# A change to a kernel

A Trainium2 kernel in raw Bass. Each change is traced through the code before it is run; then its result is given, and at the end why.

## The inputs

From the reference program:

~~~python
kernel_name = 'mk_seq_postln_d1_jaxref_r4_a4c088'
~~~

The reference program's inputs, by name, type and shape:

~~~text
L0_attn_hidden_states: float32 [2, 2048, 256]
L0_attn_w_qkv: float32 [1024, 256]
L0_attn_w_gated: float32 [512, 256]
L0_attn_w_proj: float32 [256, 512]
L0_attn_decay: float32 [8]
L0_ffn_w_gate: float32 [704, 256]
L0_ffn_w_up: float32 [704, 256]
L0_ffn_w_down: float32 [256, 704]
~~~

## The kernel

This version passes the check below. Parts that the changes do not touch are left out, as marked.

~~~python
from contextlib import ExitStack
import numpy as np
import concourse.bass as bass
from concourse import mybir
from concourse.alu_op_type import AluOpType as ALU
F32 = mybir.dt.float32
BF16 = mybir.dt.bfloat16
F32R = mybir.dt.float32r
U32 = mybir.dt.uint32
I32 = mybir.dt.int32
ACT = mybir.ActivationFunctionType
AX = mybir.AxisListType
P = 128
BATCH, SEQ, DM = 2, 2048, 256
QK, VD, HEADS = 256, 512, 8
DQ, DV = QK // HEADS, VD // HEADS
FF = 704
BLOCK = 16
KC = DM // P
CHUNKS = SEQ // P
TILES = BATCH * CHUNKS
PAIRS = QK // 2
GROUPS = 2
PER = HEADS // GROUPS
WIN = 2 * QK + 2 * VD
BANK = 512
GU = 2 * FF
GU_TILES = GU // P
VC = VD // P
# ... lines 30 to 50 left out
W4 = GU_TILES * DM + KC * FF
PIECE = W4 // PIECES
assert PIECE * PIECES == W4 and PIECE % BLOCK == 0
NORMS = HEADS + 1
ZEROED = 4
WARM = 5
LAG = 3
NORM_STEPS = 8
QUAD = 4
# ... lines 60 to 65 stand in the diff
            return ctx.enter_context(nc.sbuf_tensor(name, shape, dt))
        def psum(name, shape):
            return ctx.enter_context(nc.psum_tensor(name, shape, F32))
# ... lines 69 to 81 stand in the diff
        w4 = sb("w4", [P, W4])
        wgu_hi = sb("wgu_hi", [P, KC, GU], F32R)
        wgu_lo = sb("wgu_lo", [P, KC, GU], F32R)
        powers = sb("powers", [HEADS + 1, POW_PITCH])
        dcol = sb("dcol", [HEADS, 1])
        dq = sb("dq", [P, GROUPS, P])
        shared = sb("shared", [P, 7 * HEADS * P])
        def views(buffer, *shapes):
            parts, at = [], 0
            for shape in shapes:
                size = int(np.prod(shape))
                axes = "abc"[:len(shape)]
                dims = dict(zip(axes, shape))
                flat = buffer[:, at:at + size]
                parts.append(flat if len(shape) == 1 else flat.rearrange(f"p ({' '.join(axes)}) -> p {' '.join(axes)}", **dims))
# ... lines 97 to 103 stand in the diff
        xt = sb("xt", [P, 2, DM])
        tab = sb("tab", [P, 2, 2, PAIRS])
        qk_cos = sb("qk_cos", [P, 2, 2, PAIRS])
        qkT = sb("qkT", [P, 2 * GROUPS, P])
        qdT = sb("qdT", [P, GROUPS, P])
        kd = sb("kd", [P, QK])
        state = sb("state", [P, 2, GROUPS, DV])
        v_mean = sb("v_mean", [P, KC * HEADS])
# ... lines 112 to 115 left out
        squares = sb("squares", [P, VD])
        opened = sb("opened", [P, 2, VD])
        gatedT_hi = sb("gatedT_hi", [P, VC * P], F32R)
        gatedT_lo = sb("gatedT_lo", [P, VC * P], F32R)
        wproj_hi = sb("wproj_hi", [P, VC, DM], F32R)
        wproj_lo = sb("wproj_lo", [P, VC, DM], F32R)
        resid = sb("resid", [P, 2, DM])
        x1 = sb("x1", [P, TILES, DM])
        def quantiser(name, cols, bufs, **given):
            return {"amax": sb(name + "_amax", [P, cols // BLOCK]), "inv": sb(name + "_inv", [P, cols // BLOCK]),
                    "scale": sb(name + "_scale", [P, bufs, cols // BLOCK]),
# ... lines 127 to 130 left out
        x_fp4 = quantiser("x", 2 * DM, 1)
        x_steps = sb("x_steps", [P, TILES, DM], BF16)
        x_scales = sb("x_scales", [P, TILES, DM // BLOCK])
        to_state = 2 * (2 * QK + 3 * VD)
        silu, h, hq, _, h_unit, h_packed = views(
            shared, (FF,), (FF,), (2, FF), (to_state - 4 * FF,), (2, FF), (2, FF))
        h_steps, h_size = (h_packed[:, k].bitcast(BF16).rearrange("p (b k) -> p b k", k=FF) for k in range(2))
        (hT_hi, wdown_hi), (hT_lo, wdown_lo) = (
            views(w[:].rearrange("p c n -> p (c n)"), (2, FC * P), (FC, DM)) for w in (win_hi, win_lo))
# ... lines 140 to 147 left out
        ld_const, ld_proj, ld_w4, ld_decay = (sem(s) for s in ("ld_const", "ld_proj", "ld_w4", "ld_decay"))
        ld_win = [sem(f"ld_win{j}") for j in range(WIN // BANK)]
# ... lines 150 to 156 left out
        win_hi_ready, win_lo_ready = sem("win_hi_ready"), [sem(f"win_lo{j}_ready") for j in range(WIN // BANK)]
# ... lines 158 to 164 left out
        scores_done, ret_ready = sem("scores_done"), sem("ret_ready")
        qd_ready, kd_ready = sem("qd_ready"), sem("kd_ready")
        out_done, upd_done = sem("out_done"), sem("upd_done")
        state_summed, state_placed = sem("state_summed"), sem("state_placed")
        squared, opened_ready, heads_summed, resid_stats_done, resid_summed = (
            sem(s) for s in ("squared", "opened_ready", "heads_summed", "resid_stats_done", "resid_summed"))
        joint_step = sem("joint_step")
# ... lines 172 to 174 left out
        resid_done, x1_ready = sem("resid_done"), sem("x1_ready")
        w_turned, w_hi_ready, w_lo_ready = sem("w_turned"), sem("w_hi_ready"), sem("w_lo_ready")
# ... lines 177 to 184 left out
        pow_rows = bass.AP(tensor=pow_dram.tensor, offset=0, ap=[[POW_PITCH, HEADS + 1], [1, POW_PITCH]])
        flip = wgu_lo[:, 0, 0:(HEADS + 1) * P].bitcast(F32).rearrange("p (h t) -> p h t", t=P)
# ... lines 187 to 190 left out
        w4_gu = w4[:, 0:GU_TILES * DM].rearrange("p (r k) -> p r k", k=DM)
        w4_down = w4[:, GU_TILES * DM:W4].rearrange("p (r k) -> p r k", k=FF)
        raw, wproj = views(x1[:].rearrange("p t k -> p (t k)"), (KC, WIN), (VC, DM))
        GU_COLS = [(BANK * j, min(BANK, GU - BANK * j)) for j in range(3)]
        G1 = FF - BANK
        U1 = BANK - G1
        GU_GROUPS = [(c, r, min(4, GU_TILES - r)) for c in range(KC) for r in range(0, GU_TILES, 4)]
        W_GROUPS = len(GU_GROUPS) + FC // 2
# ... lines 199 to 204 stand in the diff
        spread = lambda t: t.unsqueeze(2).to_broadcast([P, t.shape[1], BLOCK])
        def need(eng, s, value):
            if not (isinstance(value, int) and value <= 0):
                eng.wait_ge(s, value)
# ... lines 209 to 222 left out
        def valid(n):
            return not isinstance(n, int) or 0 <= n < TILES
        def in_turn(n):
            return valid(n) and valid(n + LAG)
        def weights(n, part):
# ... lines 228 to 235 stand in the diff
            return [t for t in (n - 5, n - 4) if valid(t)]
        def columns(t, n):
            if not isinstance(n, int):
# ... lines 239 to 241 left out
        def width(n):
            return DM * len(tiles_of(n))
        def loads(n, b):
            return 16 * ((n - b) // 2 + 1) if isinstance(n, int) else 8 * (n - b) + 16
        block = ctx.enter_context(nc.Block())
        @block.sync
        def _(sp):
            def load_xf(c, b):
                n = 2 * c + b
                need(sp, x_hi_ready, n - 1)
                need(sp, x_lo_ready, n - 1)
                sp.dma_start(xf[:, b], xf_dram[c, b]).then_inc(ld_xf[b], 16)
            def load_xt(c, b):
                need(sp, resid_done, 2 * c + b - 1)
                sp.dma_start(xt[:, b], xt_dram[c, b]).then_inc(ld_xt[b], 16)
            def load_tab(c):
                need(sp, cos_done, 2 * c)
                need(sp, sin_done, 2 * c)
                sp.dma_start(tab[:], tab_dram[c]).then_inc(ld_tab, 16)
            sp.dma_start(dcol[:], decay.rearrange("(h a) -> h a", a=1)).then_inc(ld_decay, 16)
# ... lines 262 to 264 left out
            sp.dma_start(ident[:], eye).then_inc(ld_const, 16)
            sp.wait_ge(pow_step, POW_STEPS)
            sp.dma_start(pow_rows, powers[:]).then_inc(pow_saved, 16)
            sp.wait_ge(pow_saved, 16)
            sp.dma_start(flip, bass.AP(tensor=pow_dram.tensor, offset=1, ap=[[1, P], [POW_PITCH, HEADS + 1], [1, P]])).then_inc(ld_flip, 16)
            for j in range(PER):
                src = bass.AP(tensor=pow_dram.tensor, offset=j * POW_PITCH + P + 1,
                             ap=[[0, DQ], [PER * POW_PITCH, GROUPS], [1, P]])
# ... lines 273 to 279 stand in the diff
            def load_chunk(c):
                load_xf(c + 1, 0)
                load_xf(c + 1, 1)
# ... lines 283 to 286 left out
            with sp.Fori(2, CHUNKS - 1) as c:
# ... lines 288 to 291 left out
            def store(c, b):
                sp.wait_ge(out_ready, 2 * c + b + 1)
                sp.dma_start(out_dram[c, b], x1[:, 2 * c + b]).then_inc(stored[b], 16)
            with sp.Fori(0, CHUNKS - 1) as c:
                for b in range(2):
                    store(c, b)
            for b in range(2):
                sp.wait_ge(last_ready, b + 1)
                sp.dma_start(out_dram[CHUNKS - 1, b], x1[:, TILES - 2 + b]).then_inc(stored[b], 16)
            for b in range(2):
                sp.wait_ge(stored[b], 16 * CHUNKS)
        @block.scalar
        def _(act):
            for j in (1, 0, 2):
                cols = slice(BANK * j, BANK * (j + 1))
                act.dma_start(raw[:, :, cols], w_in.rearrange("(c p) n -> p c n", p=P)[:, :, cols]).then_inc(ld_win[j], 16)
            def split_x(n, b):
                act.wait_ge(ld_xf[b], loads(n, b))
                need(act, g_done, n - 1)
                act.activation(x_hi[:, b], xf[:, b], ACT.Copy).then_inc(x_hi_ready, 1)
            def copy_gatedT(n):
                act.wait_ge(gated_turned, n + 1)
                need(act, y_done, n)
                act.activation(gatedT_hi[:], turn[:], ACT.Copy).then_inc(gatedT_ready, 1)
            def round_x_from(n):
                act.wait_ge(x_fp4["step"], FP4_STEPS // 2 * (n - 2))
                part = x_fp4["rounder"][:, 0, 0:width(n)]
                act.activation(part, part, ACT.Copy, bias=ROUNDER_FROM, scale=ROUNDER_BY).then_inc(x_fp4["rounder_ready"], 2)
            def round_w_from(piece):
                act.wait_ge(w_fp4["step"], FP4_STEPS * (piece + 1))
                part = w_fp4["rounder"][:, 0]
                act.activation(part, part, ACT.Copy, bias=ROUNDER_FROM, scale=ROUNDER_BY).then_inc(w_fp4["rounder_ready"], 1)
            def size_h(n, b):
                act.wait_ge(h_fp4["step"], H_STEPS * (n + 1))
                act.activation(h_size[:, b], h_unit[:, b], ACT.Abs, scale=SIZE_BY).then_inc(h_fp4["rounder_ready"], 1)
            def copy_qkT(n):
                act.wait_ge(turned, n + 1)
                need(act, scores_done, n)
                need(act, qd_ready, n)
                act.activation(qkT[:].rearrange("p c t -> p (c t)"), turn[:], ACT.Copy).then_inc(qkT_ready, 1)
            def copy_v(n, b):
                act.wait_ge(v_done, n + 1)
                need(act, out_done, n - 1)
                act.activation(vs[:, b], proj[:, 1], ACT.Copy).then_inc(v_copied, 1)
            def open_gate(n, b):
                act.wait_ge(g_done, n + 1)
                need(act, opened_ready, n - 1)
                act.activation(gate[:, b], proj[:, 2], ACT.Silu).then_inc(gate_ready, 1)
# ... lines 340 to 346 stand in the diff
                need(act, gated_turned, n - 1)
                for k in range(HEADS):
                    cols = slice(DV * k, DV * (k + 1))
                    last = act.activation(gated[:, b, cols], opened[:, b, cols], ACT.Copy, scale=rstd[:, b, 1 + k:2 + k])
                last.then_inc(gated_ready, 1)
            def norm_x1(n):
                act.wait_ge(joint_ready, n)
                for row, t in enumerate((n - 5, n - 4)):
                    if valid(t):
                        act.activation(x1[:, t], resid[:, 1 - row], ACT.Identity, bias=shift[:, row], scale=rstd[:, row, 0:1]).then_inc(x1_ready, 1)
            def place_state(n, b):
                act.wait_ge(state_summed, n + 1)
# ... lines 359 to 365 stand in the diff
                    copy_qkT(n)
                if valid(n):
                    open_gate(n, b)
                if valid(n + 2) and not (isinstance(n, int) and n < 0):
                    split_x(n + 2, b)
                if in_turn(n - LAG):
                    copy_gatedT(n - LAG)
# ... lines 373 to 376 left out
                if carried(n - 1):
                    place_state(n - 1, 1 - b)
                if valid(n - 2):
                    normalise_heads(n - 2, b)
                if b == 1 and tiles_of(n - 1) and not (isinstance(n, int) and n == TILES - 1):
                    round_x_from(n - 1)
# ... lines 383 to 389 stand in the diff
                for group in weights(n, 1):
                    turn_weights(group)
                if b == 0 and tiles_of(n):
# ... lines 393 to 396 left out
            act.activation(squares[:, 0:1], moments[:, 0, 0:1], ACT.Silu)
            split_x(0, 0)
            for j in range(WIN // BANK):
                cols = slice(BANK * j, BANK * (j + 1))
# ... lines 401 to 403 left out
                act.activation(win_hi[:, :, cols], raw[:, :, cols], ACT.Copy).then_inc(win_hi_ready, 1)
            split_x(1, 1)
            def turn_weights(group):
                act.wait_ge(w_turned, group + 1)
                if group < len(GU_GROUPS):
                    c, r, m = GU_GROUPS[group]
                    act.activation(wgu_hi[:, c, P * r:P * (r + m)], turned_in(group)[:, 0:P * m], ACT.Copy).then_inc(w_hi_ready, 1)
# ... lines 411 to 413 left out
                old = DM if c + 2 == FC else BANK
                act.activation(wdown_hi[:, c:c + 2].rearrange("p c n -> p (c n)")[:, 0:old], src[:, 0:old], ACT.Copy).then_inc(w_hi_ready, 1)
                if old < BANK:
                    act.activation(wdown_hi[F_OLD:P, c + 1], src[F_OLD:P, old:BANK], ACT.Copy).then_inc(w_hi_ready, 1)
            def split_xq(n, b):
# ... lines 419 to 421 left out
                act.activation(xq_hi[:, b].rearrange("p c t -> p (c t)"), turn[:, 0:DM], ACT.Copy).then_inc(xq_hi_ready, 1)
# ... lines 423 to 427 left out
            def split_h(n, b):
                act.wait_ge(hT_done, n + 1)
                need(act, z_done, n - 1)
                act.activation(hT_hi[:, b], turned_h, ACT.Copy).then_inc(hT_hi_ready, 1)
            def norm_out(n, slot, ready):
                act.wait_ge(quad_ready, QUAD + ready)
                act.activation(x1[:, n], x1[:, n], ACT.Identity, bias=quad["shift"][:, slot:slot + 1], scale=quad["rstd"][:, slot:slot + 1]).then_inc(out_ready, 1)
            def norm_last_x1(n):
                act.wait_ge(quad_ready, QUAD)
                slot = n % QUAD
                act.activation(x1[:, n], x1[:, n], ACT.Identity, bias=quad["shift"][:, slot:slot + 1], scale=quad["rstd"][:, slot:slot + 1]).then_inc(x1_ready, 1)
# ... lines 439 to 484 left out
        def _(dve):
            dve.memset(state_bd[:], 0.0).then_inc(zeroed, 1)
            dve.memset(powers[:], 0.0).then_inc(zeroed, 1)
            dve.memset(state[:], 0.0).then_inc(zeroed, 1)
            dve.memset(moments[:], 1.0).then_inc(zeroed, 1)
            dve.memset(w_fp4["scale"][:], 0.0).then_inc(w_fp4["ready"], 1)
# ... lines 491 to 493 left out
            dve.tensor_copy(powers[0:HEADS, P + 1:P + 2], dcol[:]).then_inc(pow_step, 1)
# ... lines 495 to 508 left out
            def rotate_sum(n, b):
# ... lines 510 to 513 left out
                half = rot[:, b].rearrange("p (w h o e) -> p w h o e", w=2, h=HEADS, o=2)
                qk_sin = proj[:, 0].rearrange("p (w o j) -> p w o j", w=2, o=2)
                part = lambda t, o: t[:, :, o].rearrange("p w (h e) -> p w h e", h=HEADS)
                dve.tensor_tensor(half[:, :, :, 0], part(qk_cos, 0), part(qk_sin, 1), ALU.subtract)
                dve.tensor_tensor(half[:, :, :, 1], part(qk_cos, 1), part(qk_sin, 0), ALU.add).then_inc(rot_ready, 1)
            def decay_q(n):
                dve.wait_ge(qkT_ready, n + 1)
                if isinstance(n, int) and n == 0:
                    dve.wait_ge(ld_dq, 16 * PER)
                need(dve, out_done, n)
                dve.tensor_tensor(qdT[:].rearrange("p g t -> p (g t)"), turn[:, 0:GROUPS * P],
                                  dq[:].rearrange("p g t -> p (g t)"), ALU.mult).then_inc(qd_ready, 1)
            def decay_scores(n):
                dve.wait_ge(scores_done, n + 1)
                if isinstance(n, int) and n == 0:
                    dve.wait_ge(mask_ready, 1)
                need(dve, out_done, n)
                dve.tensor_tensor(ret[:].rearrange("p (j g) t -> p j (g t)", g=GROUPS), row_scores,
                                  dmask[:].rearrange("p (j g) t -> p j (g t)", g=GROUPS), ALU.mult).then_inc(ret_ready, 1)
            def add_resid(n, b):
# ... lines 534 to 540 stand in the diff
            def apply_gate(n, b):
# ... lines 542 to 548 stand in the diff
                dve.wait_ge(squared, n + 1)
                dve.tensor_reduce(moments[:, b, 2:2 + HEADS], head_cols(squares[:]), AX.X, ALU.add).then_inc(heads_summed, 1)
            def resid_moments(n, b):
                dve.bn_aggr(moments[:, b, 0:2], stats[:]).then_inc(resid_summed, 1)
            def add_last_resid(n, b):
                dve.wait_ge(y_done, n + 1)
                dve.wait_ge(ld_xt[b], loads(n, b))
                dve.tensor_tensor(x1[:, n], y, xt[:, b], ALU.add).then_inc(resid_done, 1)
            def last_stats(n):
                dve.wait_ge(resid_done, n + 1)
                dve.bn_stats(stats2[:, n % QUAD], x1[:, n]).then_inc(resid_stats_done, 1)
            def sum_state(n, b):
                dve.wait_ge(upd_done, n + 1)
                need(dve, state_placed, n - 1)
                need(dve, state_summed, n)
                for g in range(GROUPS):
                    last = dve.scalar_tensor_tensor(state[:, b, g], state[:, b, g], dq[:, g, P - 1:P], upd[:, g], ALU.mult, ALU.add)
                last.then_inc(state_summed, 1)
            def joint_done(n):
                return NORM_STEPS // 2 * (n - 2)
            def columns_of(n, t):
                return t if valid(n - 2) else t[:, :, 0:1]
            def joint_var(n):
                if valid(n - 2):
                    dve.wait_ge(heads_summed, n)
                need(dve, resid_summed, n - 3 if not isinstance(n, int) else min(n - 3, TILES))
                dve.tensor_scalar(columns_of(n, var[:]), columns_of(n, moments[:, :, 1:1 + NORMS]), EPS, None, ALU.add).then_inc(joint_step, 1)
            def joint_guess(n):
                dve.wait_ge(joint_step, joint_done(n) + 1)
                dve.tensor_scalar(columns_of(n, root[:]).bitcast(I32), columns_of(n, var[:]).bitcast(I32), -0.5, float(ROOT_GUESS),
                                  ALU.mult, ALU.add).then_inc(joint_step, 1)
            def joint_square(n):
                dve.wait_ge(joint_step, joint_done(n) + 2)
                y = columns_of(n, root[:])
                dve.tensor_tensor(columns_of(n, rsq[:]), y, y, ALU.mult).then_inc(joint_step, 1)
            def joint_product(n):
                dve.wait_ge(joint_step, joint_done(n) + 3)
                dve.scalar_tensor_tensor(columns_of(n, rsq[:]), columns_of(n, rsq[:]), -ROOT_K, columns_of(n, var[:]),
                                         ALU.mult, ALU.mult).then_inc(joint_step, 1)
            def joint_fine(n):
                dve.wait_ge(joint_step, joint_done(n) + 4)
                dve.scalar_tensor_tensor(columns_of(n, fine[:]), columns_of(n, rsq[:]), ROOT_C, columns_of(n, root[:]),
                                         ALU.add, ALU.mult).then_inc(joint_step, 1)
            def joint_fine_square(n):
                dve.wait_ge(joint_step, joint_done(n) + 5)
                z = columns_of(n, fine[:])
                dve.tensor_tensor(columns_of(n, rsq[:]), z, z, ALU.mult).then_inc(joint_step, 1)
            def joint_fine_product(n):
                dve.wait_ge(joint_step, joint_done(n) + 6)
                dve.tensor_tensor(columns_of(n, rsq[:]), columns_of(n, rsq[:]), columns_of(n, var[:]), ALU.mult).then_inc(joint_step, 1)
            def joint_poly(n):
                dve.wait_ge(joint_step, joint_done(n) + 7)
                g = columns_of(n, rsq[:])
                dve.scalar_tensor_tensor(columns_of(n, poly[:]), g, ROOT_1, g, ALU.add, ALU.mult).then_inc(joint_step, 1)
            def joint_root(n):
                dve.wait_ge(joint_step, joint_done(n) + 8)
                need(dve, gated_ready, n - 2 if not isinstance(n, int) else min(n - 2, TILES))
                need(dve, x1_ready, n - 5)
                dve.scalar_tensor_tensor(columns_of(n, rstd[:]), columns_of(n, poly[:]), ROOT_2, columns_of(n, fine[:]),
                                         ALU.add, ALU.mult).then_inc(rstd_ready, 2)
# ... lines 609 to 611 left out
            def x_max(n):
                dve.wait_ge(x1_ready, n - 3 if not isinstance(n, int) else min(n - 3, TILES))
                at = slice(0, width(n) // BLOCK)
                dve.tensor_reduce(x_fp4["amax"][:, at], over_blocks(columns(x1_flat, n)), AX.X, ALU.max, apply_absolute_value=True).then_inc(
# ... lines 616 to 618 left out
            def x_scale(n):
                at = slice(0, width(n) // BLOCK)
# ... lines 621 to 624 left out
            def x_inverse(n):
                at = slice(0, width(n) // BLOCK)
                dve.wait_ge(x_fp4["step"], x_done(n) + 2)
                dve.reciprocal(x_fp4["inv"][:, at], x_fp4["inv"][:, at]).then_inc(x_fp4["step"], 1)
# ... lines 629 to 641 left out
            def w_scale(piece):
                dve.wait_ge(w_fp4["ready"], piece + 1)
                dve.wait_ge(w_fp4["step"], FP4_STEPS * piece + 1)
                dve.tensor_scalar(w_fp4["scale"][:, 0], w_fp4["amax"][:], 1.0 / FP4_MAX, SCALE_MIN, ALU.mult, ALU.max)
# ... lines 646 to 659 left out
            def h_scale(n, b):
                need(dve, h_fp4["ready"], n - 1)
                dve.wait_ge(h_fp4["step"], H_STEPS * n + 1)
                dve.tensor_scalar(h_fp4["scale"][:, b], h_fp4["amax"][:], 1.0 / FP4_MAX, SCALE_MIN, ALU.mult, ALU.max)
# ... lines 664 to 668 left out
            def h_shift(n, b):
                dve.wait_ge(h_fp4["rounder_ready"], n + 1)
                dve.scalar_tensor_tensor(h_unit[:, b], h_size[:, b], SIZE_FROM, h_unit[:, b], ALU.max, ALU.add).then_inc(h_shifted, 1)
            def h_round(n, b):
                need(dve, h_fp4["ready"], n - 1)
                dve.wait_ge(h_shifted, n + 1)
                dve.scalar_tensor_tensor(h_steps[:, b], h_size[:, b], SIZE_FROM, h_unit[:, b], ALU.max, ALU.subtract).then_inc(h_fp4["rounded"], 1)
            def body(n, b, piece):
                joint, x, w = b == 0 and valid(n - 2), b == 1 and bool(tiles_of(n - 1)), piece is not None
# ... lines 678 to 683 stand in the diff
                    w_scale(piece)
                if x:
# ... lines 686 to 710 stand in the diff
                    joint_shift(n)
                if x and not (isinstance(n, int) and n == TILES - 1):
                    x_unit(n - 1)
                    x_exponent(n - 1)
# ... lines 715 to 723 left out
                if in_turn(n - LAG):
                    add_resid(n - LAG, 1 - b)
                    resid_stats(n - LAG, 1 - b)
                if valid(n):
                    sum_squares(n, b)
                if in_turn(n - LAG):
                    resid_moments(n - LAG, b)
                if b == 0 and tiles_of(n):
                    x_max(n)
                if isinstance(n, int) and n == -1:
                    dve.wait_ge(mask_turned, 1)
                    dve.tensor_copy(dmask[:].rearrange("p (j g) t -> p g j t", g=GROUPS),
                                    score.rearrange("p g (j t) -> p g j t", t=P)).then_inc(mask_ready, 1)
                if isinstance(n, int) and n == 0:
                    dve.wait_ge(wproj_hi_ready, 1)
                    dve.tensor_tensor(wproj_lo[:], wproj, wproj_hi[:].bitcast(F32), ALU.subtract).then_inc(wproj_lo_ready, 1)
                if isinstance(n, int) and n == 2 * LOOP_FROM - 1:
# ... lines 741 to 743 left out
            v_cols = raw[:, :, BANK:BANK + VD].rearrange("p c (h v) -> p c h v", v=DV)
# ... lines 745 to 750 left out
            dve.tensor_reduce(per_head, v_cols, AX.X, ALU.add).then_inc(v_mean_ready, 1)
# ... lines 752 to 780 left out
            def add_out(n, b):
                dve.wait_ge(z_done, n + 1)
                if isinstance(n, int) and n == 0:
                    dve.wait_ge(x1_ready, TILES - LAG)
                dve.tensor_tensor(x1[:, n], z_of(b), x1[:, n], ALU.add).then_inc(resid2_done, 1)
            def out_stats(n, slot):
                dve.wait_ge(resid2_done, n + 1)
                dve.bn_stats(stats2[:, slot], x1[:, n]).then_inc(stats2_done, 1)
# ... lines 789 to 798 left out
            def quad_var(done, slots):
                at = among(slots)
                dve.wait_ge(quad_step, done + 3)
                dve.tensor_scalar(quad["var"][:, at], moments2[:, at, 1], EPS, None, ALU.add).then_inc(quad_step, 1)
            def quad_guess(done, slots):
                at = among(slots)
                dve.wait_ge(quad_step, done + 4)
                dve.tensor_scalar(quad["root"][:, at].bitcast(I32), quad["var"][:, at].bitcast(I32), -0.5, float(ROOT_GUESS),
                                  ALU.mult, ALU.add).then_inc(quad_step, 1)
            def quad_square(done, slots):
                at = among(slots)
                dve.wait_ge(quad_step, done + 5)
                dve.tensor_tensor(quad["rsq"][:, at], quad["root"][:, at], quad["root"][:, at], ALU.mult).then_inc(quad_step, 1)
            def quad_product(done, slots):
                at = among(slots)
                dve.wait_ge(quad_step, done + 6)
                dve.scalar_tensor_tensor(quad["rsq"][:, at], quad["rsq"][:, at], -ROOT_K, quad["var"][:, at], ALU.mult, ALU.mult).then_inc(quad_step, 1)
            def quad_fine(done, slots):
                at = among(slots)
                dve.wait_ge(quad_step, done + 7)
                dve.scalar_tensor_tensor(quad["fine"][:, at], quad["rsq"][:, at], ROOT_C, quad["root"][:, at], ALU.add, ALU.mult).then_inc(quad_step, 1)
            def quad_fine_square(done, slots):
                at = among(slots)
                dve.wait_ge(quad_step, done + 8)
                dve.tensor_tensor(quad["rsq"][:, at], quad["fine"][:, at], quad["fine"][:, at], ALU.mult).then_inc(quad_step, 1)
            def quad_fine_product(done, slots):
                at = among(slots)
                dve.wait_ge(quad_step, done + 9)
                dve.tensor_tensor(quad["rsq"][:, at], quad["rsq"][:, at], quad["var"][:, at], ALU.mult).then_inc(quad_step, 1)
            def quad_poly(done, slots):
                at = among(slots)
                dve.wait_ge(quad_step, done + 10)
                dve.scalar_tensor_tensor(quad["poly"][:, at], quad["rsq"][:, at], ROOT_1, quad["rsq"][:, at], ALU.add, ALU.mult).then_inc(quad_step, 1)
            def quad_root(done, slots, first):
                at = among(slots)
# ... lines 834 to 838 left out
                dve.scalar_tensor_tensor(quad["rstd"][:, at], quad["poly"][:, at], ROOT_2, quad["fine"][:, at], ALU.add, ALU.mult).then_inc(quad_step, 1)
            def quad_shift(done, slots):
                at = among(slots)
                dve.wait_ge(quad_step, done + 12)
                dve.scalar_tensor_tensor(quad["shift"][:, at], moments2[:, at, 0], -1.0, quad["rstd"][:, at], ALU.mult, ALU.mult).then_inc(
# ... lines 844 to 866 left out
            def split_gated(n):
                dve.wait_ge(gatedT_ready, n + 1)
                need(dve, y_done, n)
                dve.tensor_tensor(gatedT_lo[:], turn[:], gatedT_hi[:].bitcast(F32), ALU.subtract).then_inc(gatedT_lo_ready, 1)
# ... lines 871 to 987 left out
            def norm_last(n, slot):
                dve.wait_ge(quad_ready, QUAD + TILES)
                dve.tensor_scalar(x1[:, n], x1[:, n], quad["rstd"][:, slot:slot + 1], quad["shift"][:, slot:slot + 1],
                                  ALU.mult, ALU.add).then_inc(last_ready, 1)
# ... lines 992 to 995 left out
            def rescale_h(n, b):
                dve.wait_ge(hT_done, n)
                dve.wait_ge(h_fp4["rounded"], n + 1)
                dve.tensor_tensor(over_blocks(hq[:, b]), over_blocks(h_steps[:, b]), spread(h_fp4["scale"][:, b]), ALU.mult).then_inc(h_fp4["ready"], 1)
            def joint_chain(n):
# ... lines 1001 to 1004 left out
                joint_fine(n)
                joint_fine_square(n)
# ... lines 1007 to 1010 left out
            def finish(n):
                if n == 0:
                    joint_chain(TILES)
                    split_gated(TILES - LAG)
            both_loops(dve, body, ffn_body, finish)
        @block.gpsimd
        def _(pool):
            def decay_k(n, b):
                pool.wait_ge(rot_ready, n + 1)
                need(pool, upd_done, n)
                if isinstance(n, int) and n == 0:
                    pool.wait_ge(mask_ready, 1)
                weight = dmask[:, :, P - 1].rearrange("p (j g) -> p g j", g=GROUPS)
                for g in range(GROUPS):
                    last = pool.tensor_tensor(kd[:, P * g:P * (g + 1)].rearrange("p (j d) -> p j d", d=DQ),
# ... lines 1026 to 1033 stand in the diff
                pool.wait_ge(x_fp4["step"], FP4_STEPS // 2 * (n - 4) + FP4_STEPS)
            def round_x1(n):
                round_up(n)
                round_down(n)
            def round_up(n):
                unit, rounder = (x_fp4[k][:, 0, 0:width(n)] for k in ("unit", "rounder"))
                pool.wait_ge(x_fp4["rounder_ready"], n - 2)
                pool.tensor_tensor(unit, unit, rounder, ALU.add).then_inc(x_fp4["rounded"], 2)
# ... lines 1042 to 1049 left out
            def round_w4(piece):
                unit, rounder = w_fp4["unit"][:, 0], w_fp4["rounder"][:, 0]
                pool.wait_ge(w_fp4["rounder_ready"], piece + 1)
                pool.tensor_tensor(unit, unit, rounder, ALU.add).then_inc(w_fp4["rounded"], 1)
                pool.wait_ge(w_fp4["rounded"], 2 * piece + 1)
                pool.tensor_tensor(unit, unit, rounder, ALU.subtract).then_inc(w_fp4["rounded"], 1)
                pool.wait_ge(w_fp4["rounded"], 2 * piece + 2)
                pool.tensor_tensor(over_blocks(w4[:, bass.ds(piece * PIECE, PIECE)]), over_blocks(unit), spread(w_fp4["scale"][:, 0]),
                                   ALU.mult).then_inc(w_fp4["ready"], 1)
            def body(n, b, piece):
# ... lines 1060 to 1067 stand in the diff
                    round_w4(piece)
                if b == 0 and tiles_of(n - 2):
                    behind_chain(n)
                    round_x1(n - 2)
            def split_win_gate():
                cols = slice(2 * BANK, WIN)
# ... lines 1074 to 1086 left out
            def rescale_h(n, b):
                need(pool, hT_done, n - 1)
                pool.wait_ge(h_fp4["rounded"], n + 1)
                pool.tensor_tensor(over_blocks(hq[:, b]), over_blocks(h_steps[:, b]), spread(h_fp4["scale"][:, b]), ALU.mult).then_inc(h_fp4["ready"], 1)
# ... lines 1091 to 1102 left out
            def normalise_last(n, b):
                pool.wait_ge(rstd_ready, n + 2 - b)
                pool.wait_ge(opened_ready, n + 1)
                pool.wait_ge(gated_turned, n - 1)
                pool.tensor_tensor(head_cols(gated[:, b]), head_cols(opened[:, b]),
                                   rstd[:, b, 1:1 + HEADS].unsqueeze(2).to_broadcast([P, HEADS, DV]), ALU.mult).then_inc(last_gated, 1)
# ... lines 1109 to 1114 left out
        def _(pe):
            def accumulate(dst, parts):
                for k, (lhs, rhs) in enumerate(parts):
                    last = pe.matmul(dst, lhs, rhs, start=k == 0, stop=k == len(parts) - 1)
                return last
            def wide(dst, lhs_hi, lhs_lo, rhs_hi, rhs_lo, cols):
                return accumulate(dst, [(lhs[:, c], rhs[:, c, cols]) for lhs, rhs in
                                        ((lhs_hi, rhs_hi), (lhs_hi, rhs_lo), (lhs_lo, rhs_hi)) for c in range(KC)])
            def project(n, b, part, done):
                if isinstance(n, int) and n == 0:
                    pe.wait_ge(win_lo_ready[part], 1)
                wide(proj[:, part], x_hi[:, b], x_lo[:, b], win_hi, win_lo, slice(BANK * part, BANK * (part + 1))).then_inc(done, 1)
# ... lines 1127 to 1130 left out
            def project_v(n, b):
                need(pe, v_copied, n)
                need(pe, ret_ready, n)
                project(n, b, 1, v_done)
            def project_gate(n, b):
                need(pe, gate_ready, n)
                need(pe, ret_ready, n)
                project(n, b, 2, g_done)
            def turn_qk(n, b):
                if isinstance(n, int) and n == 0:
                    pe.wait_ge(ld_const, 16)
                pe.wait_ge(rot_ready, n + 1)
                need(pe, gatedT_lo_ready, n - LAG)
                for m in range(2 * GROUPS):
                    last = pe.transpose(turn[:, P * m:P * (m + 1)], rot[:, b, P * m:P * (m + 1)], ident[:])
                last.then_inc(turned, 1)
            def scores(n):
                if isinstance(n, int) and n == 0:
                    pe.wait_ge(mask_ready, 1)
                pe.wait_ge(qkT_ready, n + 1)
# ... lines 1151 to 1156 stand in the diff
                        last = pe.matmul(row_scores[:, j, P * g:P * (g + 1)], qkT[rows, GROUPS + g], qkT[rows, g], start=True, stop=True)
                last.then_inc(scores_done, 1)
            def cross(n, b):
                pe.wait_ge(qd_ready, n + 1)
# ... lines 1161 to 1185 stand in the diff
                else:
                    pe.wait_ge(gated_ready, n + 1)
                if isinstance(n, int) and n >= TILES - LAG:
                    pe.wait_ge(xq_lo_ready, {TILES - 3: 1, TILES - 2: 3, TILES - 1: 4}[n])
                else:
                    pe.wait_ge(qd_ready, n + LAG + 1)
                for c in range(VC):
                    last = pe.transpose(turn[:, P * c:P * (c + 1)], gated[:, b, P * c:P * (c + 1)], ident[:])
                last.then_inc(gated_turned, 1)
            def project_out(n):
                pe.wait_ge(gatedT_lo_ready, n + 1)
# ... lines 1197 to 1204 stand in the diff
                    turn_qk(n, b)
                if valid(n + 1):
                    project_qk(n + 1, 1 - b)
                if valid(n):
                    scores(n)
                if in_turn(n - LAG):
                    turn_gated(n - LAG, 1 - b)
                if carried(n):
# ... lines 1213 to 1219 left out
                if isinstance(n, int) and n == -1:
# ... lines 1221 to 1225 left out
                if in_turn(n - LAG):
                    project_out(n - LAG)
# ... lines 1228 to 1231 left out
            def flip_mask():
                pe.wait_ge(ld_flip, 16)
                for g in range(GROUPS):
                    last = pe.matmul(score[:, g], flip[:, HEADS], flip[:, PER * g:PER * (g + 1)], start=True, stop=True)
# ... lines 1236 to 1242 stand in the diff
                    for left in (rot_ready, v_copied, gate_ready, ret_ready):
                        pe.wait_ge(left, TILES)
                need(pe, w_lo_ready, group - 2 if group < len(GU_GROUPS) else group - 1 if group == W_GROUPS - 1 else 0)
# ... lines 1246 to 1249 left out
                else:
                    c = 2 * (group - len(GU_GROUPS))
                    for m in range(2):
                        for r in range(KC):
                            last = pe.transpose(turned_in(group)[:, DM * m + P * r:DM * m + P * (r + 1)],
                                                w4_down[:, r, F_AT[c + m]:F_AT[c + m] + P], ident[:])
                last.then_inc(w_turned, 1)
            def gate_up(n, b, j):
                lo, width = GU_COLS[j]
                if j == 0:
                    pe.wait_ge(xq_lo_ready, n + 1)
                    if isinstance(n, int) and n == 0:
                        pe.wait_ge(w_lo_ready, len(GU_GROUPS))
                need(pe, silu_done[0] if j == 0 else h_done, n)
                wide(proj[:, j, 0:width], xq_hi[:, b], xq_lo[:, b], wgu_hi, wgu_lo, slice(lo, lo + width)).then_inc(gu_done[j], 1)
            def turn_h(n, b):
# ... lines 1266 to 1269 left out
                for c in range(FC):
                    last = pe.transpose(score[:, c // 4, P * (c % 4):P * (c % 4 + 1)], hq[:, b, F_AT[c]:F_AT[c] + P], ident[:])
                last.then_inc(hT_done, 1)
            def turn_xq(n, b):
                pe.wait_ge(xq_ready, n + 1)
                if n in (1, 3, 4):
                    pe.wait_ge(gatedT_lo_ready, TILES - LAG + {1: 1, 3: 2, 4: 3}[n])
# ... lines 1277 to 1280 left out
            def down(n, b):
                pe.wait_ge(hT_lo_ready, n + 1)
                need(pe, resid2_done, n - 1)
                if isinstance(n, int) and n == 1:
                    pe.wait_ge(resid_done, TILES)
# ... lines 1286 to 1313 left out
def xpos_tables():
# ... lines 1315 to 1319 left out
    scale = scale_vec[None, :] ** (pos[:, None].astype(np.float64) / 512.0)
    by = (scale * DQ ** -0.5, 1.0 / scale)
    return np.stack([np.stack([f(angle) * s for s in by], 1) for f in (np.cos, np.sin)], 1).astype(np.float32)
def kernel(L0_attn_hidden_states, L0_attn_w_qkv, L0_attn_w_gated, L0_attn_w_proj, L0_attn_decay,
# ... lines 1324 to 1328 left out
    rows = [wqkv[o + e:o + QK:2] for o in (0, QK) for e in (0, 1)] + [wqkv[2 * QK:], np.asarray(L0_attn_w_gated)]
# ... lines 1330 to 1348 left out
~~~

## The check

Each version is built for the chip and then run in the instruction-level simulator with its race detector on. The run must end, and the outputs must be finite and agree with the reference within bounds. A version can fail by a data race, a semaphore race, a deadlock, NaN or inf, wrong values, a read of memory that it has not written, or a refusal by the build. The simulator fills memory that was never written with NaN and refuses most reads of bytes that still belong to an earlier tile.

## Change 1, to the kernel above

~~~diff
--- before.py
+++ after.py
@@ -60,6 +60,9 @@
 QUAD_STEPS = 12
 def slot(h):
     return 2 * (h % PER) + h // PER
+def place(h):
+    g, j = divmod(h, PER)
+    return PER * (j // 2) + 2 * g + j % 2
 def retention_ffn(nc, x_tok, x_feat, w_in, w_proj, w_gu, w_down, decay, tables, eye, pow_dram, out):
     with ExitStack() as ctx:
         def sb(name, shape, dt=F32):
@@ -69,13 +72,12 @@
         def sem(name):
             return ctx.enter_context(nc.semaphore(name))
         turn = psum("turn", [P, BANK])
-        wide_banks = psum("wide_banks", [P, 5, BANK])
+        wide_banks = psum("wide_banks", [P, 7, BANK])
         proj, score = wide_banks[:, 0:3], wide_banks[:, 3:5]
         row_scores = wide_banks[:, 1:5, 0:GROUPS * P]
-        mixed = psum("mixed", [P, BANK])
-        upd_y = psum("upd_y", [P, GROUPS * DV + DM])
-        upd = upd_y[:, 0:GROUPS * DV].rearrange("p (g v) -> p g v", v=DV)
-        y = upd_y[:, GROUPS * DV:]
+        mixed = wide_banks[:, 5:7, DM:BANK]
+        y = score[:, 1, DM:BANK]
+        upd = wide_banks[:, 6, 0:GROUPS * DV].rearrange("p (g v) -> p g v", v=DV)
         ident = sb("ident", [P, P])
         win_hi = sb("win_hi", [P, KC, WIN], F32R)
         win_lo = sb("win_lo", [P, KC, WIN], F32R)
@@ -97,7 +99,7 @@
                 at += size
             return parts
         rot, vs, gate, gated, state_bd, ret, dmask = views(
-            shared, (2, 2 * QK), (2, VD), (2, VD), (2, VD), (2, GROUPS, PER * DV), (HEADS, P), (HEADS, P))
+            shared, (2, 2 * QK), (2, VD), (2, VD), (2, VD), (2, GROUPS, 2 * DV), (HEADS, P), (HEADS, P))
         xf = sb("xf", [P, 2, KC, P])
         x_hi = sb("x_hi", [P, 2, KC, P], F32R)
         x_lo = sb("x_lo", [P, 2, KC, P], F32R)
@@ -199,6 +201,7 @@
         W_PARTS = [range(0, 3), range(3, 5), range(5, len(GU_GROUPS))]
         flat = lambda t: t.rearrange("p g t -> p (g t)")
         turned_h, fresh_up = flat(score)[:, 0:FC * P], flat(proj[:, 1:3])[:, G1:G1 + FF]
+        halves = lambda t: t.rearrange("p (r c) -> p r c", r=2)
         head_cols = lambda t: t.rearrange("p (h v) -> p h v", v=DV)
         x1_flat, steps_flat, scales_flat = (t[:].rearrange("p t k -> p (t k)") for t in (x1, x_steps, x_scales))
         over_blocks = lambda t: t.rearrange("p (b e) -> p b e", e=BLOCK)
@@ -228,8 +231,10 @@
             return W_PARTS[part] if isinstance(n, int) and n == TILES - 1 else ()
         def turned_in(group):
             return proj[:, group % 3] if group < len(GU_GROUPS) else score[:, group % 2]
+        def y_of(n):
+            return wide_banks[:, 6, 0:DM] if isinstance(n, int) and n >= TILES - LAG else y
         def z_of(b):
-            return (y if b else mixed[:, 0:DM])
+            return wide_banks[:, 5 + b, 0:DM]
         def carried(n):
             return valid(n) and valid(n + BATCH)
         def tiles_of(n):
@@ -273,7 +278,8 @@
                 sp.dma_start(dq[DQ * j:DQ * (j + 1)], src).then_inc(ld_dq, 16)
             load_xf(1, 0)
             load_xf(1, 1)
-            sp.dma_start(wproj[:], w_proj.rearrange("(c p) n -> p c n", p=P)).then_inc(ld_proj, 16)
+            for r in range(2):
+                sp.dma_start(wproj[:, 2 * r:2 * r + 2], w_proj.rearrange("(g r p) n -> r p g n", g=GROUPS, p=P)[r]).then_inc(ld_proj, 16)
             sp.dma_start(w4_gu, w_gu.rearrange("(r p) k -> p r k", p=P)).then_inc(ld_w4, 16)
             sp.dma_start(w4_down, w_down.rearrange("(r p) k -> p r k", p=P)).then_inc(ld_w4, 16)
             load_tab(1)
@@ -340,7 +346,7 @@
             def square_heads(n):
                 act.wait_ge(out_done, n + 1)
                 need(act, heads_summed, n)
-                act.activation(squares[:], mixed[:], ACT.Square, scale=DV ** -0.5).then_inc(squared, 1)
+                act.activation(halves(squares[:]), mixed, ACT.Square, scale=DV ** -0.5).then_inc(squared, 1)
             def normalise_heads(n, b):
                 act.wait_ge(rstd_ready, n + 2 - b)
                 act.wait_ge(opened_ready, n + 1)
@@ -359,7 +365,7 @@
                 act.wait_ge(out_done, n + 1)
                 for j in range(PER):
                     rows = slice(DQ * j, DQ * (j + 1))
-                    last = act.activation(state_bd[rows, b, :, DV * j:DV * (j + 1)], state[rows, b], ACT.Copy)
+                    last = act.activation(state_bd[rows, b, :, DV * (j % 2):DV * (j % 2 + 1)], state[rows, b], ACT.Copy)
                 last.then_inc(state_placed, 1)
             def body(n, b, piece):
                 if valid(n):
@@ -383,7 +389,7 @@
                 if valid(n + 1):
                     copy_v(n + 1, 1 - b)
                 if isinstance(n, int) and n == 0:
-                    act.wait_ge(ld_proj, 16)
+                    act.wait_ge(ld_proj, 32)
                     act.activation(wproj_hi[:], wproj, ACT.Copy).then_inc(wproj_hi_ready, 1)
                 if valid(n):
                     square_heads(n)
@@ -534,7 +540,7 @@
                 dve.wait_ge(y_done, n + 1)
                 dve.wait_ge(ld_xt[b], loads(n, b))
                 need(dve, x1_ready, n - 1)
-                dve.tensor_tensor(resid[:, b], y, xt[:, b], ALU.add).then_inc(resid_done, 1)
+                dve.tensor_tensor(resid[:, b], y_of(n), xt[:, b], ALU.add).then_inc(resid_done, 1)
             def resid_stats(n, b):
                 dve.wait_ge(resid_done, n + 1)
                 dve.bn_stats(stats[:], resid[:, b]).then_inc(resid_stats_done, 1)
@@ -542,7 +548,8 @@
                 dve.wait_ge(squared, n + 1)
                 dve.wait_ge(gate_ready, n + 1)
                 need(dve, gated_ready, n - 1)
-                dve.tensor_tensor(opened[:, b], mixed[:], gate[:, b], ALU.mult).then_inc(opened_ready, 1)
+                dve.tensor_tensor(opened[:, b].rearrange("p (r g c) -> p r g c", r=2, g=GROUPS), mixed.rearrange("p r (g c) -> p r g c", g=GROUPS),
+                                  gate[:, b].rearrange("p (g r c) -> p r g c", g=GROUPS, r=2), ALU.mult).then_inc(opened_ready, 1)
             def sum_squares(n, b):
                 need(dve, resid_stats_done, n - LAG + 1)
                 need(dve, joint_ready, n - b)
@@ -678,6 +685,10 @@
                 if joint:
                     joint_var(n)
                     joint_guess(n)
+                if valid(n):
+                    decay_q(n)
+                if valid(n):
+                    decay_scores(n)
                 if x:
                     x_scale(n - 1)
                 if w and b == 1:
@@ -686,25 +697,22 @@
                     x_inverse(n - 1)
                 if w and b == 1:
                     w_inverse(piece)
-                if valid(n):
-                    decay_q(n)
                 if joint:
                     joint_square(n)
                     joint_product(n)
-                    joint_fine(n)
-                    joint_fine_square(n)
-                if valid(n):
-                    decay_scores(n)
+                if carried(n):
+                    sum_state(n, b)
                 if w and b == 1:
                     w_unit(piece)
                     w_exponent(piece)
                 if in_turn(n - LAG):
                     split_gated(n - LAG)
+                if joint:
+                    joint_fine(n)
                 for group in weights(n, 0):
                     turn_weights(group)
-                if carried(n):
-                    sum_state(n, b)
                 if joint:
+                    joint_fine_square(n)
                     joint_fine_product(n)
                     joint_poly(n)
                     joint_root(n)
@@ -1026,8 +1034,8 @@
                                               rot[:, b, QK + P * g:QK + P * (g + 1)].rearrange("p (j d) -> p j d", d=DQ),
                                               weight[:, g].unsqueeze(2).to_broadcast([P, PER, DQ]), ALU.mult)
                 last.then_inc(kd_ready, 1)
-            def behind_fine(n):
-                pool.wait_ge(joint_step, NORM_STEPS // 2 * (n - 2) + 6)
+            def behind_queries(n):
+                pool.wait_ge(qd_ready, n + 1)
             def behind_chain(n):
                 pool.wait_ge(joint_ready, n)
             def behind_x_exponent(n):
@@ -1060,8 +1068,8 @@
                 if carried(n):
                     decay_k(n, b)
                 if valid(n + 2) and not (isinstance(n, int) and n < 0):
-                    if b == 0 and valid(n - 2):
-                        behind_fine(n)
+                    if valid(n - 2):
+                        behind_queries(n)
                     split_x(n + 2, b)
                 if piece is not None and b == 1:
                     behind_x_exponent(n - 1)
@@ -1151,6 +1159,7 @@
                 pe.wait_ge(v_copied, n + 1)
                 pe.wait_ge(gate_ready, n + 1)
                 need(pe, ret_ready, n)
+                need(pe, resid_done, n - LAG)
                 for g in range(GROUPS):
                     for j in range(PER):
                         rows = slice(DQ * j, DQ * (j + 1))
@@ -1161,25 +1170,31 @@
                 need(pe, state_placed, n - 1)
                 need(pe, opened_ready, n)
                 for g in range(GROUPS):
-                    pe.matmul(mixed[:, PER * DV * g:PER * DV * (g + 1)], qdT[:, g], state_bd[:, b, g],
-                              start=g == 0, stop=False, skip_group_check=True)
+                    for r in range(2):
+                        rows = slice(2 * DQ * r, 2 * DQ * (r + 1))
+                        last = pe.matmul(mixed[:, r, 2 * DV * g:2 * DV * (g + 1)], qdT[rows, g], state_bd[rows, b, g],
+                                         start=g == 0, stop=False, skip_group_check=True)
+                if carried(n):
+                    last.then_inc(upd_done, 1)
             def mix(n, b):
                 pe.wait_ge(ret_ready, n + 1)
+                if carried(n):
+                    pe.wait_ge(state_summed, n + 1)
                 for k in range(HEADS):
-                    last = pe.matmul(mixed[:, DV * k:DV * (k + 1)], ret[:, slot(k)], vs[:, b, DV * k:DV * (k + 1)],
-                                     start=False, stop=k == HEADS - 1, skip_group_check=True)
+                    r, at = place(k) // PER, place(k) % PER
+                    last = pe.matmul(mixed[:, r, DV * at:DV * (at + 1)], ret[:, slot(k)], vs[:, b, DV * k:DV * (k + 1)],
+                                     start=False, stop=k >= HEADS - 2, skip_group_check=True)
                 last.then_inc(out_done, 1)
             def update(n, b):
                 pe.wait_ge(kd_ready, n + 1)
                 pe.wait_ge(v_copied, n + 1)
                 need(pe, state_summed, n)
-                need(pe, resid_done, n - LAG)
+                need(pe, opened_ready, n)
                 for g in range(GROUPS):
                     for j in range(PER):
                         k = PER * g + j
-                        last = pe.matmul(upd[DQ * j:DQ * (j + 1), g], kd[:, DQ * k:DQ * (k + 1)], vs[:, b, DV * k:DV * (k + 1)],
-                                         start=True, stop=True)
-                last.then_inc(upd_done, 1)
+                        pe.matmul(upd[DQ * j:DQ * (j + 1), g], kd[:, DQ * k:DQ * (k + 1)], vs[:, b, DV * k:DV * (k + 1)],
+                                  start=True, stop=True)
             def turn_gated(n, b):
                 if isinstance(n, int) and n >= TILES - 2:
                     pe.wait_ge(last_gated, n - (TILES - 2) + 1)
@@ -1197,8 +1212,11 @@
                 if isinstance(n, int) and n == 0:
                     pe.wait_ge(wproj_lo_ready, 1)
                 need(pe, resid_done, n)
-                pe.wait_ge(state_summed, n + LAG + 1 if not isinstance(n, int) else min(n + LAG + 1, TILES - BATCH))
-                accumulate(y, [(t[:, P * c:P * (c + 1)], w[:, c]) for t, w in
+                if isinstance(n, int) and n >= TILES - LAG:
+                    pe.wait_ge(opened_ready, TILES)
+                else:
+                    pe.wait_ge(ret_ready, n + LAG + 1)
+                accumulate(y_of(n), [(t[:, P * c:P * (c + 1)], w[:, c]) for t, w in
                                ((gatedT_hi, wproj_hi), (gatedT_hi, wproj_lo), (gatedT_lo, wproj_hi)) for c in range(VC)]).then_inc(y_done, 1)
             def body(n, b, piece):
                 if valid(n):
@@ -1236,7 +1254,7 @@
                 last.then_inc(mask_turned, 1)
             pe.wait_ge(zeroed, 1)
             for _ in range(WARM):
-                pe.matmul(turn[:], state_bd[:, 0, 0, 0:P], state_bd[:, 0].rearrange("p g v -> p (g v)"), start=True, stop=True)
+                pe.matmul(turn[:], state_bd[:, 0, 0], state_bd[:].rearrange("p b g v -> p (b g v)"), start=True, stop=True)
             def turn_weights(group):
                 if group == 0:
                     pe.wait_ge(w_fp4["ready"], PIECES + 1)
~~~

### Trace

1. The diff, in order.
- `place(h)` is added.
- PSUM: `wide_banks` grows from 5 to 7 banks. `mixed` becomes banks 5 and 6, columns 256:512. `y` becomes bank 4, columns 256:512. `upd` becomes bank 6, columns 0:128.
- `state_bd` shrinks to `(2, GROUPS, 2 * DV)`.
- `halves` and `y_of(n)` are added; `z_of` now gives bank 5+b, columns 0:256.
- `wproj` is loaded by two DMAs, and `ld_proj` is awaited at 32.
- `square_heads`, `place_state`, `add_resid` and `apply_gate` get new views.
- The DVE body moves `decay_q`, `decay_scores`, `sum_state` and parts of the joint chain.
- Pool: `behind_fine` becomes `behind_queries`.
- PE: `scores` gains a wait on `resid_done`. `cross` is split by r and carries `upd_done`. `mix` waits on `state_summed`. `update` waits on `opened_ready`. `project_out` writes `y_of(n)` with new waits. The warm-up operands change.

2. PSUM space: `turn` takes 1 bank and `wide_banks` 7, which makes 8 of 8 where the old count was 1+5+1+1 = 8. `mixed` is [P,2,256], 512 columns in all. It fits.

3. Views on `shared`: 1024+1024+1024+1024+512+1024+1024 = 6656, inside 7168. `to_state` = 2*(512+1536) = 4096 is still where `state_bd` starts. The warm-up uses `state_bd[:, 0, 0]` (128 columns) and the whole of it (512 columns), zeroed before `zeroed` reaches 1. Legal.

4. Do the heads still match after the permutation? `place(h)` for h = 4g+j is 4*(j//2)+2g+j%2, so h=0..7 gives 0,1,4,5,2,3,6,7. `mix` writes r = place//4, at = place%4: head 2 goes to bank 5+1, column block 0. `apply_gate` orders `opened` as (r, g, c) and reads the gate through `(g r c)`, so position 4 takes gate head 2. `wproj` chunk 2r+g holds rows g*256+r*128+p, the same order. `place_state` puts j at column DV*(j%2) in rows 32j, and `cross` r takes rows 64r to 64r+63, which hold j = 2r and 2r+1. Consistent.

5. Accumulation bits in bank 6. `upd` uses start=True in the bank where `mixed` accumulates. Could it clear an open group? `cross` now carries `upd_done`, so `update` is issued ahead of it on PE; the Trainium skill's PSUM page says matmuls complete in program order. `cross` starts at g=0 in each bank, g=1 overwrites cleared columns, and `mix` adds without start. The two r row tiles write different banks, as the PSUM page demands of different row tiles. No group is cleared midway.

6. Readers of bank 6. `sum_state(n)` reads `upd` after `upd_done`, and `mix` waits `state_summed` n+1 before writing that bank. `square_heads` follows `out_done`, hence `mix`. `apply_gate` waits `squared`, so ACT and DVE do not read it together. `update(n)` waits `opened_ready` n, after the previous gate read. Closed by those waits.

7. Bank 4: scores in columns 0:256, `y` in 256:512. `scores(n)` waits `resid_done` n-3, so `add_resid(n-4)` has left. `project_out(n)` waits `ret_ready` n+4, so `decay_scores(n+3)` has left. For n=10: scores(10) needs `resid_done` 7 and `project_out(7)` needs `ret_ready` 11. Ordered.

8. Does the new order of DVE deadlock? `sum_state(n)` needs `cross(n)`, which needs `qd_ready` n+1 from `decay_q(n)`, now earlier on DVE, and `state_placed` n-1 and `opened_ready` n, from older tiles. `decay_scores(n)` needs `scores(n)`, which needs the add of tile n-4 from an earlier body. `behind_queries` waits on the same early `decay_q`. No printed line closes a cycle.

9. Last tiles. TILES = 32, LAG = 3. `project_out(n)` for n = 29, 30, 31 writes `y_of(n)` = `wide_banks[:, 6, 0:DM]`. Which line reads those? `add_resid` now uses `y_of(n)`, but the body calls it under `in_turn(n - LAG)`, which demands valid(n): with n at most 31, only tiles 0 to 28. There `y_of` always equals `y`.

10. Tiles 29 to 31 then belong to `add_last_resid`, since `down` waits `resid_done` at TILES = 32 and `add_resid` supplies 29. Its callers are left out, but its definition is printed and lies in no hunk: `dve.tensor_tensor(x1[:, n], y, xt[:, b], ALU.add)`. The name `y` is now `score[:, 1, DM:BANK]`, bank 4. It waits `y_done` n+1, that is, for the matmuls into bank 6, and then reads bank 4.

11. What is there? Columns 256:512 of bank 4 last held `y` of tile 28, or a later `turned_in(7)` = `score[:, 1]`, a turned block of the down weights. Both are written and finite, so no NaN. Tiles 29, 30 and 31 get the residual input plus another tile's projection, or weights, in place of their own. The error goes through `norm_last_x1` into the feed-forward part and the stored output. The sums in bank 6 are read by nobody.

12. Could a race come first? The stale read of bank 4 is ordered behind `project_out` on PE, but the feed-forward also writes `score`: `turn_h` writes chunks 4 and 5 into bank 4, columns 0:256. Whether one can run beside the read of tile 30 or 31 depends on `ffn_body`, which is left out. Likewise `turn_weights(7)` against the read of `y(28)`. A bank conflict is possible, not shown.

13. `z_of(1)` shares bank 6, columns 0:256, with the last `y_of`; `down(1)` waits `resid_done` 32, which keeps the order.

14. Ranking: the wrong bank in `add_last_resid` holds on every schedule and gives finite wrong values in three of 32 tiles. A bank conflict on the same misplaced read is the second possibility. The forecast is wrong values.

Verdict before the run: it gives wrong values (chance of passing: 5 in 100).

### Result

The version failed with a data race.

~~~text
PsumBankConflict: PSUM bank conflict (core 0): DVE READ(wide_banks) and the earlier PE WRITE(wide_banks) both use PSUM bank 5, partitions 0-31, and nothing orders them: the earlier instruction is PE instruction #2123 and engine DVE is only synchronized with PE instructions through #2119.
Prior Instruction I-4750 :  PE Matmult out=[dt.float32@wide_banks_set+2432:[[3584, 128], [1, 128]]] in=[dt.float32@ident_set:[[128, 128], [1, 128]], dt.float32@w4_set+3904:[[4224, 128], [1, 128]]] start_tensor_calc=True stop_tensor_calc=True is_transpose=True tile_size=(128, 128) tile_position=(0, 0)  update:S[w_turned]++1
Current Instruction I-2005 : DVE TensorTensor wait:S[ld_xt1]>=240 out=[dt.float32@x1_set+7424:[[8192, 128], [1, 256]]] in=[dt.float32@wide_banks_set+2304:[[3584, 128], [1, 256]], dt.float32@xt_set+256:[[512, 128], [1, 256]]] op=AluOpType.add  update:S[resid_done]++1
~~~

## Trying a fix

Step 10 found it. The DVE add writes `x1_set+7424`, tile 29, and reads `wide_banks_set+2304`, bank 4 of `wide_banks`; the Matmult, `turned_in(7)`, writes that bank at `+2432`. `add_last_resid` must read `y_of(n)`, since `project_out` and `add_resid` already use it.

~~~diff
--- before.py
+++ after.py
@@ -561,5 +561,5 @@
                 dve.wait_ge(y_done, n + 1)
                 dve.wait_ge(ld_xt[b], loads(n, b))
-                dve.tensor_tensor(x1[:, n], y, xt[:, b], ALU.add).then_inc(resid_done, 1)
+                dve.tensor_tensor(x1[:, n], y_of(n), xt[:, b], ALU.add).then_inc(resid_done, 1)
             def last_stats(n):
                 dve.wait_ge(resid_done, n + 1)
~~~

The last three adds leave bank 4 and read the sums in bank 6, behind `y_done`. `project_out` of tiles 30 and 31 waits for `resid_done`, and `down(1)` waits for it at `TILES`, so bank 6 is guarded. No wait, count or buffer changes. The remaining risk is a left-out reader of `y`, or the turned weights meeting tile 28's add; the wait of `project_out(29)` likely covers the latter. Chance of passing: 88 in 100.

The patched version passed the check.

The run confirms that reading `y_of(n)` removes the conflict and that the values agree with the reference; the patched version was not run on a chip. The patch cures the fault, adds no order and gives up no part of the change. The forecast's "The last three adds" rests on callers that are left out, as does its remark on tile 28, which it marks as likely. The passing run reported neither remaining risk.

## Why change 1 failed

The case turns on bank and order. Two engines on one PSUM bank and the same partitions need something that orders them, and the message says that nothing does. The columns overlap too: the 128 columns written from `+2432` lie inside the 256 read from `+2304`. Here `need(pe, w_lo_ready, ...)` asks for 0 in group 7, so it adds no wait, and no printed line holds the transposes for this add.

Before the change `y` lay in `upd_y`, which it shared with `upd` and not with `score`, so the turned weights used another bank.

A chip would be harmed: the operand is wrong in any case, and the Trainium skill's PSUM page says an overlap raises `PSUM_COLLISION` with wrong data for the reader (not run).

The trace in hindsight. Steps 9 to 11 found the right line and are correct about the stale bank. Step 12 stopped short. It named `turn_weights(7)` only against the read of `y(28)`, treated tiles 30 and 31 as threatened by `turn_h`, and called a conflict "possible, not shown".

The writer was on the page: step 11 itself names `turned_in(7)` = `score[:, 1]`. `y_of` sends the last tiles to bank 6, so nothing that concerns their adds need hold the weights back from bank 4. PE program order puts the transposes after `project_out(29)`, but does not order DVE's read against them.

Step 12's other suspicion, the read of `y(28)`, is closed for a group issued after `project_out(29)` by `need(pe, resid_done, n)` there; the patched version keeps it. Step 14 then ranked wrong values first, though the run stopped at the unordered pair.

To carry over. When a change moves a PSUM result to another bank for some tiles, check every reader of the old name. For each stale reader, list who else now writes the old bank and whether anything orders that writer against the reader, before forecasting wrong values.
